# A change to a kernel

A Trainium2 kernel in raw Bass for eight cores. Each change is traced through the code before it is run; then its result is given, and at the end why.

## The inputs

From the reference program:

~~~python
kernel_name = 'mk_seq_preln_d1_jaxref_1024_43f8e2'
~~~

The reference program's inputs, by name, type and shape, before any split over the cores:

~~~text
L0_attn_x: float32 [8, 2048, 1024]
L0_attn_Wq: float32 [8, 16, 1024, 64]
L0_attn_bq: float32 [8, 16, 64]
L0_attn_Wk: float32 [8, 16, 1024, 64]
L0_attn_bk: float32 [8, 16, 64]
L0_attn_Wv: float32 [8, 16, 1024, 64]
L0_attn_bv: float32 [8, 16, 64]
L0_attn_Wo: float32 [8, 1024, 1024]
L0_attn_bo: float32 [8, 1024]
L0_attn_ln1_s: float32 [8, 1024]
L0_attn_ln1_b: float32 [8, 1024]
L0_attn_W1: float32 [8, 1024, 4096]
L0_attn_b1: float32 [8, 4096]
L0_attn_W2: float32 [8, 4096, 1024]
L0_attn_b2: float32 [8, 1024]
L0_attn_ln2_s: float32 [8, 1024]
L0_attn_ln2_b: float32 [8, 1024]
L0_ffn_norm_g: float32 [1024]
L0_ffn_norm_b: float32 [1024]
L0_ffn_slot_g: float32 [1024]
L0_ffn_slot_b: float32 [1024]
L0_ffn_scale: float32 [1]
L0_ffn_slot_embeds: float32 [16, 64, 1024]
L0_ffn_Wg: float32 [16, 1024, 2048]
L0_ffn_bg: float32 [16, 2048]
L0_ffn_Wu: float32 [16, 1024, 2048]
L0_ffn_bu: float32 [16, 2048]
L0_ffn_Wd: float32 [16, 2048, 1024]
L0_ffn_bd: float32 [16, 1024]
~~~

## The kernel

This version passes the check below. Parts that the changes do not touch are left out, as marked.

~~~python
import numpy as np
import concourse.bass as bass
import concourse.mybir as mybir
from concourse.bass_utils import run_bass_kernel_spmd
from contextlib import ExitStack
F32 = mybir.dt.float32
BF16 = mybir.dt.bfloat16
AF = mybir.ActivationFunctionType
ALU = mybir.AluOpType
AX = mybir.AxisListType
P, D, S = 128, 1024, 2048
DC, FC, NSUB = 8, 32, 8
NT, T = 4, 512
NEXP, SLOT, ES = 16, 64, 1024
# ... lines 15 to 17 left out
NSLOT = 12
EBLK = 384
ESLOT = 8
BCOLS = 104
B_BQ, B_BK, B_BV, B_BO, B_B1, B_B2 = 0, 8, 16, 24, 32, 64
B_L1S, B_L1B, B_L2S, B_L2B = 72, 80, 88, 96
C_SK, C_SKV, C_SUMK, C_SUMKV, C_KV = 0, 32, 64, 72, 80
# ... lines 25 to 35 stand in the diff
DOWN = ([(c, t) for c in range(DC) for t in (0, 1)],
        [(c, t) for c in range(6) for t in (2, 3)] + [(6, 2), (7, 2), (6, 3), (7, 3)],
        [(c, t) for t in (2, 3) for c in range(DC)])
def layer_units(i):
    for c, t in KVQ:
        for kind in "kvq":
            yield kind, i, c, t
    for t in range(NT):
# ... lines 44 to 56 left out
_in = {}
for _u, _x in enumerate(UNITS):
# ... lines 59 to 66 left out
for _x in UNITS:
    _kind = "o" if _x[0] == "d" else _x[0]
# ... lines 69 to 72 left out
        for j, kind in ((1, "k"), (2, "v"), (0, "q")):
# ... lines 74 to 88 left out
LAST = 2 * NSUB
# ... lines 90 to 95 left out
def tile_no(n, t):
    if n >= LAST:
        return 4 * LAST + 2 + END_TILES.index((n, t))
    return 4 * n + t + (4 if n < 0 else 2)
# ... lines 100 to 129 left out
for _n in range(1, LAST + 1):
    _kind, _i = ("o", (_n - 1) // 2) if _n % 2 else ("d", _n // 2 - 1)
    for _t in range(NT):
# ... lines 133 to 141 left out
        if _n < LAST or _t < 2:
            _prev = max(_prev + 8, later(AT[(_kind, _i, 7, _t)] + summed(_n), 24))
# ... lines 144 to 146 left out
        _list.sort(key=lambda x: pair_no(*x))
S0 = next(u for u in ROWS if ROWS[u] == (LAST, 0))
# ... lines 149 to 221 stand in the diff
    wblk = nc.dram_tensor("wblk", [NSUB * NBLK, P, 1024], F32, kind="ExternalInput").ap()
    bblob = nc.dram_tensor("bblob", [P, NSUB * BCOLS], F32, kind="ExternalInput").ap()
    ident = nc.dram_tensor("ident", [P, P], F32, kind="ExternalInput").ap()
# ... lines 225 to 234 stand in the diff
        CONSTS = st.enter_context(nc.sbuf_tensor("consts", [P, 112], F32))
        IDENTB = st.enter_context(nc.sbuf_tensor("identb", [P, P], BF16))
        IDENTF = st.enter_context(nc.sbuf_tensor("identf", [P, P], F32))
        FCONST = st.enter_context(nc.sbuf_tensor("fconst", [P, 48], F32))
        XB = st.enter_context(nc.sbuf_tensor("xb", [P, DC * S], BF16))
        H = st.enter_context(nc.sbuf_tensor("h", [P, DC * S], F32))
        RING = st.enter_context(nc.sbuf_tensor("ring", [P, NSLOT * 1024], BF16))
        YB = st.enter_context(nc.sbuf_tensor("yb", [P, 4 * T], F32))
        SQ = st.enter_context(nc.sbuf_tensor("sq", [P, 4 * T], BF16))
        XP = st.enter_context(nc.sbuf_tensor("xp", [P, 2 * T], BF16))
        R = st.enter_context(nc.sbuf_tensor("rstd", [P, T], F32))
        MR = st.enter_context(nc.sbuf_tensor("mrstd", [P, T], F32))
        BIAS = st.enter_context(nc.sbuf_tensor("bias", [P, NSUB * BCOLS], F32))
        ONES = st.enter_context(nc.sbuf_tensor("ones", [P, P], BF16))
# ... lines 249 to 254 stand in the diff
            return CONSTS[:, c:c + 1]
        ST3 = STREAM.ap().rearrange("p (c s) -> p c s", c=DC)
        def mm(te, out, w, x, start, stop):
            return te.matmul(out, w, x, start=start, stop=stop, skip_group_check=True)
        ld_se, ld_b, ld_id, ld_fc, st_se = sem("ld_se"), sem("ld_b"), sem("ld_id"), sem("ld_fc"), sem("st_se")
        ld_x = [sem(f"ld_x{t}") for t in range(NT)]
# ... lines 261 to 268 stand in the diff
        a_g, v_r, a_sqp, v_xp, a_h = sem("a_g"), sem("v_r"), sem("a_sqp"), sem("v_xp"), sem("a_h")
        a_row, v_row, v_app, a_xb, v_aff = sem("a_row"), sem("v_row"), sem("v_app"), sem("a_xb"), sem("v_aff")
        a_x0, v_x0, a_xn = sem("a_x0"), sem("v_x0"), sem("a_xn")
        p_m, p_blk = sem("p_m"), sem("p_blk")
        v_x, a_x, v_mx, a_e, v_es, v_t, a_t = (sem("v_x"), sem("a_x"), sem("v_mx"), sem("a_e"), sem("v_es"),
                                               sem("v_t"), sem("a_t"))
        v_s, a_s, v_mb, a_f, v_fs, v_c = sem("v_s"), sem("a_s"), sem("v_mb"), sem("a_f"), sem("v_fs"), sem("v_c")
        a_gl, v_gu, v_gt, a_eo, v_y = sem("a_gl"), sem("v_gu"), sem("v_gt"), sem("a_eo"), sem("v_y")
# ... lines 277 to 296 left out
        def xb(c, t):
            return XB[:, c * S + t * T: c * S + (t + 1) * T]
        def sums(t, j):
            return XBF3[:, 4 * j:4 * j + 4, t * 256:(t + 1) * 256].rearrange("p (c h) s -> p c h s", h=2)
        def quarters(x):
            return x.rearrange("p c (h s) -> p c h s", h=2)
# ... lines 303 to 316 stand in the diff
            return bank.ap().bitcast(BF16)[:, 0:1024]
# ... lines 318 to 326 stand in the diff
                if x[1] < 12:
                    return a_x, x[1] + 1
                return (a_x, 13 + (x[1] - 12) // 2) if x[1] % 2 else (v_x, (x[1] - 12) // 2 + 1)
            if kind == "a":
                return a_e, 4 * x[1] + x[2] + 1
# ... lines 332 to 338 stand in the diff
                return v_c, x[1] + 1
            if kind in "gu":
                return (a_gl if kind == "g" else v_gu), 4 * x[1] + x[2] + 1
# ... lines 342 to 354 stand in the diff
            return two(SQ, pair_no(n, t, p) % 2)
        def xp_sum(n, t, p):
# ... lines 357 to 359 left out
            return XP[:, (k % 2) * T:(k % 2 + 1) * T].unsqueeze(1)
# ... lines 361 to 365 left out
        def msq_bank(t):
            return PB[4 + 2 * (t % 2)]
        def mean_bank(t):
            return PB[5 + 2 * (t % 2)]
        XI3 = ximg.rearrange("p (c s) -> p c s", c=DC)
# ... lines 371 to 406 stand in the diff
            for b in range(len(BLOCKS)):
                if b >= NSLOT:
                    gp.wait_ge(p_u, DONE[b - NSLOT] + 1)
# ... lines 410 to 415 stand in the diff
                te.wait_ge(v_xp, 4 * r + 4)
                te.wait_ge(v_row, 2 * BANK_TILE[r] + 2)
                mm(te, msq_bank(t)[:, 0:T], ONES[:], XP[:, T:2 * T], True, True)
                mm(te, mean_bank(t)[:, 0:T], ONES[:], XP[:, 0:T], True, True).then_inc(p_stat, 4)
# ... lines 420 to 422 left out
            if p == 0 and tile_no(n, t) >= 2:
                te.wait_ge(v_row, 2 * BANK_TILE[tile_no(n, t)] + 2)
# ... lines 425 to 431 left out
        def pe_layers(te):
# ... lines 433 to 442 left out
            for u in range(NU):
# ... lines 444 to 483 left out
                else:
                    for q in range(4):
                        alone = i == NSUB - 1 and t >= 2
                        w = block((kind, i, t if alone else t - t % 2, c, q), alone or t % 2 == 0)
                        for j in range(8):
# ... lines 489 to 493 left out
                            last = mm(te, bank, w[:, j * P:(j + 1) * P], h1(fc, t), fc == 0, fc == FC - 1)
# ... lines 495 to 505 left out
        def pe_experts(te):
            te.wait_ge(v_id, 1)
            def free(x):
                for b in BEFORE[x]:
                    kind = b[0]
                    if kind == "n":
                        te.wait_ge(v_row, 2 * tile_no(LAST + 1, b[1]) + 2)
# ... lines 513 to 516 left out
            for x in PARTS:
                kind = x[0]
                if x == ("x", 8):
# ... lines 520 to 528 stand in the diff
                    k = x[1]
                    te.wait_ge(a_xn, 8 * (k // 4) + 8)
                    for dc in range(DC):
                        last = te.transpose(half_bf(bank, dc), XB[:, dc * S + k * P: dc * S + (k + 1) * P], IDENTB[:])
                elif kind == "a":
                    _, eb, t = x
                    if eb == 0 and t == 0:
                        te.wait_ge(ld_s2, 16)
                    for dc in range(DC):
                        last = mm(te, bank[:, 0:T], HBF[:, HB_SE + dc * ES + eb * P: HB_SE + dc * ES + (eb + 1) * P],
                                  xb(dc, t), dc == 0, dc == DC - 1)
                elif kind == "t":
                    _, eb, h = x
                    te.wait_ge(v_es, 3 * eb + 3)
                    for k in range(8):
# ... lines 544 to 558 stand in the diff
                        last = mm(te, bank[:, 0:T], XB[:, dc * S + k * P: dc * S + (k + 1) * P],
                                  HBF[:, HB_SE + dc * ES + h * T: HB_SE + dc * ES + (h + 1) * T], dc == 0, dc == DC - 1)
                elif kind == "c":
                    k = x[1]
                    te.wait_ge(v_fs, 3 * k + 3)
                    for p in range(8):
                        last = te.transpose(half_bf(bank, p), e_tokens(k)[:, p * P:(p + 1) * P], IDENTB[:])
# ... lines 566 to 578 stand in the diff
                                last = mm(te, bank[e * SLOT:(e + 1) * SLOT, 0:T], RING[:, o:o + SLOT],
# ... lines 580 to 622 stand in the diff
                ac.wait_ge(v_x0, 8 * t + 2 * p + 2)
            elif n > 0:
                ac.wait_ge(v_r, residual_no(n, t, p) + 1)
            if summed(n):
# ... lines 627 to 629 left out
                if p == 1:
                    ac.wait_ge(p_stat, 4 * tile_no(n, 0))
                if add_no(n, t, p) >= 2:
                    ac.wait_ge(v_ss, add_no(n, t, p) - 1)
# ... lines 634 to 646 left out
        def act_rstd(ac, n, t):
            r = tile_no(n, t)
            ac.wait_ge(v_row, 2 * r + 1)
            if n == LAST + 1:
                ac.activation(R[:], R[:], AF.Ln, bias=ccol(C_EPS2), scale=1.0 + EPS_TOP).then_inc(a_row, 1)
            else:
                ac.activation(R[:], R[:], AF.Ln, bias=ccol(C_EPST if n <= 0 else C_EPSS)).then_inc(a_row, 1)
            ac.wait_ge(a_row, 3 * r + 2)
            ac.activation(R[:], R[:], AF.Exp, scale=-0.5).then_inc(a_row, 1)
        def act_xb(ac, n, t, c):
            ac.wait_ge(v_app, 4 * tile_no(n, t) + 2 * (c // 4) + 2)
            src = tile_of(n, t, c, c + 1)
            if n < 0:
                o = 16384 + c * ES + t * T
                if c == 0 and t == 0:
                    ac.wait_ge(v_sg, 2)
# ... lines 663 to 668 stand in the diff
                ac.activation(XB3[:, c:c + 1, t * T:(t + 1) * T], src, AF.Identity, bias=bcol(i, b + c),
                              scale=bcol(i, s + c)).then_inc(a_xb, 1)
        def act_x0(ac, t, c):
# ... lines 672 to 674 left out
            ac.activation(x, x, AF.Identity, bias=bcol(NSUB - 1, B_L2B + c)).then_inc(a_x0, 1)
        def act_xn(ac, t, c):
            if c == 0:
                ac.wait_ge(v_x0, (16, 16, 24, 32)[t])
            ac.wait_ge(v_app, 4 * tile_no(LAST + 1, t) + 2 * (c // 4) + 2)
            tmp = TMP3 if t == 2 else YB4
            ac.activation(halves(XB3[:, c:c + 1, t * T:(t + 1) * T]), tmp[:, c % 4:c % 4 + 1], AF.Identity,
                          bias=FCONST[:, FC_NB + c:FC_NB + c + 1],
# ... lines 683 to 787 left out
        def act_experts(ac):
# ... lines 789 to 803 left out
            act_rstd(ac, LAST + 1, 3)
            for k in range(8, 12):
# ... lines 806 to 813 stand in the diff
                    eb = x[1]
                    ac.wait_ge(v_mx, 5 * eb + 5)
                    if eb >= 2:
                        ac.wait_ge(p_m, PART[("t", eb - 2, 1)] + 1)
                    for t in range(NT):
                        ac.activation(e_slots(eb)[:, t * T:(t + 1) * T], PB[BANK[("a", eb, t)]][:, 0:T], AF.Exp,
                                      bias=ccol(C_NM + eb % 2),
# ... lines 821 to 854 stand in the diff
                ve.wait_ge(v_x0, 8 * t + 2 * p + 2)
            if (n, t) == (LAST + 1, 2):
                ve.wait_ge(v_x0, 24)
            elif k >= 2:
                ve.wait_ge(p_stat, k - 1)
            ve.tensor_tensor(xp_sum(n, t, p), tile_of(n, t, 2 * p, 2 * p + 1),
                             tile_of(n, t, 2 * p + 1, 2 * p + 2), ALU.add).then_inc(v_xp, 1)
        def dve_sum(ve, n, t, p):
            if p == 1:
                ve.tensor_tensor(sums(t, 0), quarters(xpair(t, 0)), quarters(xpair(t, 1)), ALU.add).then_inc(v_xs, 1)
            elif p > 1:
                ve.wait_ge(v_xs, xs_no(n, t, p - 1) + 1)
                ve.tensor_tensor(sums(t, 0), sums(t, 0), quarters(xpair(t, p)), ALU.add).then_inc(v_xs, 1)
# ... lines 868 to 939 left out
        def dve_att(ve, i, c, hf):
# ... lines 941 to 944 left out
            ve.scalar_tensor_tensor(HBF[:, c * S + hf * 1024: c * S + hf * 1024 + 1024],
                                    hcols(H_QF[c % 3] + 1024 * hf, 1024), ccol(C_KV + c),
                                    hcols(H_Z + 1024 * hf, 1024), ALU.mult, ALU.mult).then_inc(v_att, 1)
        def dve_layers(ve):
            ve.memset(ccol(C_EPST), EPS_TOP)
            ve.memset(ccol(C_EPSS), EPS_SUB)
            ve.memset(ccol(C_EPS2), EPS_TOP * EPS_TOP)
            ve.memset(ONES[:], 1.0 / D).then_inc(v_one, 1)
            ve.wait_ge(ld_fc, 16)
            ve.tensor_scalar(CONSTS[:, C_SG:C_SG + 8], FCONST[:, FC_SG:FC_SG + 8], FCONST[:, FC_SCALE:FC_SCALE + 1],
                             None, ALU.mult).then_inc(v_sg, 1)
            ve.tensor_scalar(CONSTS[:, C_SB:C_SB + 8], FCONST[:, FC_SB:FC_SB + 8], FCONST[:, FC_SCALE:FC_SCALE + 1],
# ... lines 957 to 962 stand in the diff
            for k, (n, t) in enumerate(FIRST):
                if k + 1 < len(FIRST):
# ... lines 965 to 975 left out
            for u in range(NU):
# ... lines 977 to 979 left out
                if kind == "k":
                    ve.wait_ge(a_k, NTH[x] + 1)
                    ve.scalar_tensor_tensor(hcols(H_E1), hcols(H_E1), 1.0, hcols(H_R1), ALU.min, ALU.add,
                                            accum_out=ccol(C_SK + 4 * c + t)).then_inc(v_kf, 1)
                elif kind == "v":
                    ve.wait_ge(p_u, u + 1)
                    ve.wait_ge(v_kf, NTH[x] + 1)
                    ve.scalar_tensor_tensor(hcols(H_R1), hcols(H_E1), 1.0, bank, ALU.mult, ALU.mult,
                                            accum_out=ccol(C_SKV + 4 * c + t)).then_inc(v_v, 1)
# ... lines 989 to 1059 left out
        def dve_experts(ve):
# ... lines 1061 to 1072 left out
            def scale_slots(eb):
                ve.wait_ge(a_e, 4 * eb + 4)
                ve.reduce_sum(ccol(C_S1 + eb % 2), CONSTS[:, C_SM + 4 * (eb % 2):C_SM + 4 * (eb % 2) + 4],
                              axis=AX.X).then_inc(v_es, 1)
                ve.wait_ge(v_es, 3 * eb + 1)
                ve.reciprocal(ccol(C_RS + eb % 2), ccol(C_S1 + eb % 2)).then_inc(v_es, 1)
                ve.wait_ge(v_es, 3 * eb + 2)
# ... lines 1080 to 1098 stand in the diff
                    ve.tensor_copy(HBF[:, o:o + D], eight(bank)).then_inc(v_x, 1)
                elif kind == "a":
                    _, eb, t = x
                    ve.wait_ge(p_m, m + 1)
# ... lines 1103 to 1141 stand in the diff
                    ve.wait_ge(a_gl, n + 1)
                    if n >= 4:
                        ve.wait_ge(p_m, PART[("r", x[1] - 1, x[2] // 2)] + 1)
                    ve.tensor_tensor(SQ[:, x[2] * T:(x[2] + 1) * T], (MR if n % 2 else R)[:], bank[:, 0:T],
                                     ALU.mult).then_inc(v_gu, 1)
                elif kind == "r":
                    _, p, h = x
                    ve.wait_ge(p_m, m + 1)
                    ve.tensor_copy(YBB[:, h * 1024:(h + 1) * 1024], eight(bank)).then_inc(v_gt, 1)
                elif kind == "y":
                    _, n, c, t = x
# ... lines 1153 to 1159 stand in the diff
            pe_experts(te)
        def scalar(ac):
# ... lines 1162 to 1184 left out
def prep_blobs(inp):
    f32 = np.float32
    blobs = {}
# ... lines 1188 to 1197 left out
    for i in range(NSUB):
# ... lines 1199 to 1206 left out
        img[:, B_L1B:B_L1B + 8] = _colimg(np.asarray(inp["L0_attn_ln1_b"][i], f32))
        img[:, B_L2S:B_L2S + 8] = _colimg(np.asarray(inp["L0_attn_ln2_s"][i], f32))
        img[:, B_L2B:B_L2B + 8] = _colimg(np.asarray(inp["L0_attn_ln2_b"][i], f32))
        bs.append(img)
    blobs["bblob"] = np.concatenate(bs, axis=1)
    blobs["ident"] = np.eye(P, dtype=f32)
    se = np.asarray(inp["L0_ffn_slot_embeds"], f32).reshape(ES, D)
# ... lines 1214 to 1225 stand in the diff
    fcb[:, FC_NG:FC_NG + 8] = _colimg(np.asarray(inp["L0_ffn_norm_g"], f32))
    fcb[:, FC_NB:FC_NB + 8] = _colimg(np.asarray(inp["L0_ffn_norm_b"], f32))
# ... lines 1228 to 1241 stand in the diff
    blobs = prep_blobs(inputs)
    nc = build_nc()
    in_maps = []
    for c in range(8):
        m = dict(blobs)
        m["ximg"] = _img_fm(np.ascontiguousarray(x[c]))
        in_maps.append(m)
# ... lines 1249 to 1254 left out
~~~

## The check

Each version is built for the chip and then run in the instruction-level simulator with its race detector on. The run must end, and the outputs must be finite and agree with the reference within bounds. A version can fail by a data race, a semaphore race, a deadlock, NaN or inf, wrong values, a read of memory that it has not written, or a refusal by the build. The simulator fills memory that was never written with NaN and refuses most reads of bytes that still belong to an earlier tile.

## Change 1, to the kernel above

~~~diff
--- before.py
+++ after.py
@@ -25,11 +25,12 @@
 C_EPST, C_EPSS, C_EPS2 = 88, 89, 90
 C_SG, C_SB = 91, 99
 C_MX, C_NM, C_SM, C_S1, C_RS = 0, 8, 16, 24, 26
-C_MXB, C_NMB, C_SMB, C_S1B, C_RSB = 32, 36, 40, 44, 46
-FC_NG, FC_NB, FC_SG, FC_SB, FC_SCALE = 0, 8, 16, 24, 32
+C_MXB, C_NMB, C_SMB, C_S1B, C_RSB = 32, 40, 44, 52, 56
+FC_NG, FC_NB, FC_SG, FC_SB, FC_SCALE, FC_M1, FC_M2 = 0, 8, 16, 24, 32, 40, 41
 H_Z, H_E0, H_R0, H_E1, H_R1 = 12288, 14336, 14848, 15360, 15872
 H_QF = (8192, 10240, 6144)
-HB_DT, HB_EO, HB_SE, HB_XT, HB_EW = 0, 0, 8192, 16384, 16384
+HB_EO, HB_DT, HB_SE, HB_XT, HB_EW = 0, 4096, 8192, 16384, 16384
+EMOVE = 192
 RB_SL, RB_E = 0, 8192
 KVQ = [(0, 0), (0, 1), (1, 0), (1, 1), (2, 0), (2, 1), (0, 2), (1, 2), (2, 2), (0, 3), (1, 3), (2, 3)]
 KVQ += [(c, t) for c in range(3, DC) for t in range(NT)]
@@ -149,73 +150,88 @@
 S2 = AT[("d", NSUB - 1, 0, 2)]
 S3 = AT[("d", NSUB - 1, 0, 3)]
 GROUPS = ((0, 1, 2, 3), (4, 5, 6), (7,))
+YS = [("y", n, c, t) for n in range(2) for t in range(NT) for c in range(DC)]
+YS += [("y", 2, 4 * q + c, t) for q in range(2) for t in range(NT) for c in range(4)]
+YAT = {6: (0, 5, 5, 4, 5, 5, 4, 4), 7: (4, 6, 6, 6, 5, 5, 8, 8)}
+def beside(p):
+    at = [[] for _ in range(8)]
+    if p < 4:
+        e1, e2 = 2 * p + 1, 2 * p + 2
+        if p > 0:
+            at[0] += [("t", 2 * p, 0), ("t", 2 * p, 1)]
+            at[1] += [("s", 2 * p, 0), ("s", 2 * p, 1)]
+        at[1] += [("a", e1, 0)]
+        at[2] += [("a", e1, t) for t in (1, 2, 3)]
+        at[3] += [("t", e1, 0), ("t", e1, 1), ("r", p, 1), ("s", e1, 0), ("s", e1, 1)]
+        for j in range(4):
+            at[4 + j] += [("a", e2, j)] if p < 3 else [("b", j, 0), ("b", j, 1)]
+        return at
+    if p == 4:
+        order = (("c0", "c1", "b4"), ("c2", "c3", "b5"), ("c4", "b6"), ("c5", "c6"), ("b7",), ("b8",), ("b9",), ("b10",))
+    elif p == 5:
+        order = (("c7", "c8", "b11"), ("c9", "c10", "b12"), ("c11", "b13"), ("c12", "c13"), ("b14",), ("b15",), (), ())
+    else:
+        order = (("c14", "c15"),) if p == 6 else ()
+    for j, names in enumerate(order):
+        for name in names:
+            k = int(name[1:])
+            at[j] += [("c", k)] if name[0] == "c" else [("b", k, 0), ("b", k, 1)]
+    if p >= 6:
+        for j in range(8):
+            k = 32 * (p - 6) + sum(YAT[p][:j])
+            at[j] += YS[k:k + YAT[p][j]]
+    at[3].append(("r", p, 1))
+    return at
 def expert_units():
     for k in range(12):
         yield "x", k
     for t in range(3):
         yield "a", 0, t
-    for k in range(12, 16):
+    for k in (12, 13):
         yield "x", k
-    for eb in range(8):
-        for t in range(3 if eb == 0 else 0, NT):
-            yield "a", eb, t
-        if eb > 0:
-            yield "t", eb - 1, 0
-            yield "t", eb - 1, 1
-        if eb == 4:
-            for dc in range(DC):
-                yield "s", 0, dc
-    for h in range(2):
-        yield "b", 0, h
-    for h in range(2):
-        yield "t", 7, h
-    for dc in range(DC):
-        yield "s", 1, dc
-    ys = [("y", n, c, t) for n in range(2) for t in range(NT) for c in range(DC)]
-    done = 0
+    yield "a", 0, 3
+    for k in (14, 15):
+        yield "x", k
+    for kind in "ts":
+        for h in range(2):
+            yield kind, 0, h
     for p in range(NEXP // 2):
-        for j in range(4):
-            yield "g", p, j
-            yield "u", p, j
-            if j == 2:
-                yield "r", p, 0
-            if p < 4:
-                k = 4 * p + j + 1
-                if k < 16:
-                    yield "b", k, 0
-                    yield "b", k, 1
-                yield "c", k - 1
-            for _ in range({4: 4, 5: 4, 7: 8}.get(p, 0)):
-                yield ys[done]
-                done += 1
-        yield "r", p, 1
-        yield "w", p
-    for t in range(NT):
-        for c in range(DC):
-            yield "y", 2, c, t
+        at = beside(p)
+        for j in range(8):
+            if j < 4:
+                yield "g", p, j
+                yield "u", p, j
+                if j == 2:
+                    yield "r", p, 0
+            else:
+                yield "w", p, (j - 4) // 2, j % 2
+            yield from at[j]
+    yield from YS[80:]
 PARTS = list(expert_units())
-PART = {x: k for k, x in enumerate(PARTS)}
+PART = {x: k for k, x in enumerate(x for x in PARTS if x[0] != "w" or x[3] == 1)}
 BANK = {}
 BEFORE = {}
 _in = {0: UNITS[NU - 4], 1: UNITS[NU - 3], 2: UNITS[NU - 2], 3: UNITS[NU - 1],
        4: ("n", 2), 5: ("n", 2), 6: ("n", 3), 7: ("n", 3)}
 _in.update({UBANK[_u]: UNITS[_u] for _u in range(NU - 4, NU)})
-_turn = {"main": 0, "six": 0}
+_turn = 0
 for _x in PARTS:
-    if _x[0] == "x" and _x[1] >= 12:
-        BANK[_x] = (3, 4, 5, 3)[_x[1] - 12]
-    elif _x[0] in "as":
-        BANK[_x] = _turn["six"] % 6
-        _turn["six"] += 1
-    elif _x[0] in "xbguy":
-        BANK[_x] = _turn["main"] % 4
-        _turn["main"] += 1
+    _kind = _x[0]
+    if _kind == "x":
+        BANK[_x] = _x[1] % 4 if _x[1] < 12 else 4 + _x[1] % 2
+    elif _kind == "a":
+        BANK[_x] = _x[2]
+    elif _kind == "b":
+        BANK[_x] = 2 * (_x[1] % 2) + _x[2]
+    elif _kind == "y":
+        BANK[_x] = _turn % 4
+        _turn += 1
     else:
-        BANK[_x] = {"t": 6 + _x[-1], "c": 4, "r": 5, "w": 6}[_x[0]]
-    BEFORE[_x] = [_in[BANK[_x]]] + ([_in[7]] if _x[0] == "w" else [])
+        BANK[_x] = {"g": 4, "u": 5, "t": 6 + _x[-1], "s": 6 + _x[-1], "r": 6 + _x[-1], "c": 6 + _x[1] % 2,
+                    "w": 6 + _x[2] if _kind == "w" else 0}[_kind]
+    BEFORE[_x] = [] if _kind == "w" and _x[3] == 1 else [_in[BANK[_x]]]
     _in[BANK[_x]] = _x
-    if _x[0] == "w":
-        _in[7] = _x
+YNO = {_x: k for k, _x in enumerate(x for x in PARTS if x[0] == "y")}
 def build_nc():
     nc = bass.Bass("TRN2", target_bir_lowering=False)
     ximg = nc.dram_tensor("ximg", [P, DC * S], F32, kind="ExternalInput").ap()
@@ -225,10 +241,12 @@
     seimg = nc.dram_tensor("seimg", [P, DC * ES], F32, kind="ExternalInput").ap()
     ewblk = nc.dram_tensor("ewblk", [EBLK, P, 2048], F32, kind="ExternalInput").ap()
     fcb = nc.dram_tensor("fcb", [P, 48], F32, kind="ExternalInput").ap()
-    bgimg = nc.dram_tensor("bgimg", [P, 1024], F32, kind="ExternalInput").ap()
-    bdimg = nc.dram_tensor("bdimg", [P, 512], F32, kind="ExternalInput").ap()
+    bgimg = nc.dram_tensor("bgimg", [P, 2560], F32, kind="ExternalInput").ap()
+    selimg = nc.dram_tensor("selimg", [P, 1024], F32, kind="ExternalInput").ap()
     ewb = nc.dram_tensor("ewb", [EBLK, P, 2048], BF16).ap()
     seb = nc.dram_tensor("seb", [P, DC * ES], BF16).ap()
+    bgb = nc.dram_tensor("bgb", [P, 2560], BF16).ap()
+    xsp = nc.dram_tensor("xsp", [P, DC * 1024], F32).ap()
     y = nc.dram_tensor("y", [P, DC * S], F32, kind="ExternalOutput").ap()
     with ExitStack() as st:
         STREAM = st.enter_context(nc.sbuf_tensor("stream", [P, DC * S], F32))
@@ -249,6 +267,7 @@
         PB = [st.enter_context(nc.psum_tensor(f"pb{j}", [P, T], F32)) for j in range(8)]
         HBF = H.ap().bitcast(BF16)
         XBF = XB.ap().bitcast(F32)
+        SBF = STREAM.ap().bitcast(BF16)
         def sem(name):
             return st.enter_context(nc.semaphore(name))
         def ccol(c):
@@ -261,8 +280,9 @@
         ld_w = [sem(f"ld_w{j}") for j in range(NSLOT)]
         ld_r = [sem(f"ld_r{t}") for t in range(NT)]
         ld_c, ld_s2, ld_bg, ld_bd, st_y = sem("ld_c"), sem("ld_s2"), sem("ld_bg"), sem("ld_bd"), sem("st_y")
-        ld_e = [sem(f"ld_e{j}") for j in range(ESLOT)]
-        v_id, v_sel, v_xs, v_ss = sem("v_id"), sem("v_sel"), sem("v_xs"), sem("v_ss")
+        st_bg, ld_sel, st_x, ld_rx = sem("st_bg"), sem("ld_sel"), sem("st_x"), sem("ld_rx")
+        ld_e = [sem(f"ld_e{j}") for j in range(2 * ESLOT)]
+        v_id, v_tab, v_xs, v_ss = sem("v_id"), sem("v_tab"), sem("v_xs"), sem("v_ss")
         v_one, v_sg, p_u, p_stat = sem("v_one"), sem("v_sg"), sem("p_u"), sem("p_stat")
         a_k, a_q, v_kf, v_v, v_qf = sem("a_k"), sem("a_q"), sem("v_kf"), sem("v_v"), sem("v_qf")
         v_sum, a_z, v_att = sem("v_sum"), sem("a_z"), sem("v_att")
@@ -303,14 +323,21 @@
         def ring(b):
             return RING[:, (b % NSLOT) * 1024:(b % NSLOT + 1) * 1024]
         def ew(b):
+            if b < EMOVE:
+                return SBF[:, (b % ESLOT) * 4096:(b % ESLOT) * 4096 + 2048]
             return HBF[:, HB_EW + (b % ESLOT) * 2048:HB_EW + (b % ESLOT + 1) * 2048]
+        def loaded(b):
+            if b < EMOVE:
+                return ld_e[b % ESLOT], 16 * (b // ESLOT + 1)
+            return ld_e[ESLOT + b % ESLOT], 16 * ((b - EMOVE) // ESLOT + 1)
         def two(buf, j):
             return buf[:, j * 2 * T:(j + 1) * 2 * T].rearrange("p (c s) -> p c s", c=2)
         FIRST = [(-1, 0), (-1, 1)] + [(0, t) for t in range(NT)]
-        BGT = RING[:, 10240:12288].bitcast(F32)
-        BDT = XP.ap().bitcast(F32)
-        SEL = YB[:, 1024:2048]
         YBB = YB.ap().bitcast(BF16)
+        BGT = YBB[:, 2048:4096]
+        BDT = BIAS.ap().bitcast(BF16)[:, 0:T]
+        SEL = XP
+        TAB, RAW, REST = XB[:, 0:2560], XBF[:, 2048:4608], XBF[:, 4608:7168]
         def half_bf(bank, k):
             return bank.ap().bitcast(BF16)[:, k * P:(k + 1) * P]
         def eight(bank):
@@ -318,9 +345,9 @@
         def e_slots(eb):
             return RING[:, RB_E + (eb % 2) * 2048:RB_E + (eb % 2 + 1) * 2048]
         def e_tokens(k):
-            return RING[:, RB_E + (k % 2) * 1024:RB_E + (k % 2 + 1) * 1024]
+            return RING[:, RB_E + (k % 4) * 1024:RB_E + (k % 4 + 1) * 1024]
         def pair_rows(q, p):
-            return SEL[32 * q:32 * q + 16, p * P:(p + 1) * P]
+            return SEL[64 * q:64 * q + 48, p * P:(p + 1) * P]
         def emptied_part(x):
             kind = x[0]
             if kind == "x":
@@ -332,7 +359,7 @@
             if kind == "t":
                 return (a_t if x[2] else v_t), x[1] + 1
             if kind == "s":
-                return (a_s if x[2] % 2 else v_s), 4 * x[1] + x[2] // 2 + 1
+                return (a_s if x[2] else v_s), x[1] + 1
             if kind == "b":
                 return a_f, 2 * x[1] + x[2] + 1
             if kind == "c":
@@ -342,13 +369,16 @@
             if kind == "r":
                 return v_gt, 2 * x[1] + x[2] + 1
             if kind == "w":
-                return a_eo, 2 * x[1] + 2
-            return v_y, 32 * x[1] + 8 * x[3] + x[2] + 1
+                return a_eo, 2 * x[1] + x[2] + 1
+            return v_y, YNO[x] + 1
         def dispatch(eb, h):
-            d3 = HBF[:, HB_DT:HB_DT + 16 * T].rearrange("p (k e) -> p k e", k=16)
-            return d3[:, 8 * h:8 * h + 8, (eb % 4) * P:(eb % 4 + 1) * P]
-        def slots(eh, dc):
-            return RING[:, RB_SL + dc * ES + eh * T:RB_SL + dc * ES + (eh + 1) * T]
+            o = HB_DT + (eb % 2) * 2048 + h * 1024
+            return HBF[:, o:o + 1024]
+        def slots(eb, h):
+            s3 = RING[:, RB_SL:RB_SL + DC * ES].rearrange("p (c s) -> p c s", c=DC)
+            return s3[:, 4 * h:4 * h + 4, eb * P:(eb + 1) * P]
+        def four(bank):
+            return bank[:, 0:T].rearrange("p (c s) -> p c s", c=4)
         def sq_pair(n, t, p):
             if (n, t) == (LAST + 1, 2):
                 return XB3[:, 2 * p:2 * p + 2, 3 * T:4 * T]
@@ -371,36 +401,52 @@
         def sync(sy):
             sy.dma_start(out=FCONST[:], in_=fcb).then_inc(ld_fc, 16)
             sy.dma_start(out=IDENTF[:], in_=ident).then_inc(ld_id, 16)
+            sy.dma_start(out=RAW, in_=bgimg).then_inc(ld_bg, 16)
             sy.dma_start(out=H[:, 0:DC * ES], in_=seimg).then_inc(ld_se, 16)
             for t in range(NT):
                 sy.dma_start(out=ST3[:, :, t * T:(t + 1) * T], in_=XI3[:, :, t * T:(t + 1) * T]).then_inc(ld_x[t], 16)
             sy.dma_start(out=BIAS[:], in_=bblob).then_inc(ld_b, 16)
+            sy.wait_ge(v_tab, 4)
+            sy.dma_start(out=bgb, in_=TAB).then_inc(st_bg, 16)
             sy.wait_ge(a_xb, 16)
             sy.dma_start(out=seb, in_=HBF[:, 16384:16384 + DC * ES]).then_inc(st_se, 16)
             sy.wait_ge(p_u, AT[("f", NSUB - 1, FC - 1, 1)] + 1)
             sy.dma_start(out=x0_tile(0), in_=XI3[:, :, 0:T]).then_inc(ld_r[0], 16)
             sy.wait_ge(v_x0, 8)
             sy.dma_start(out=x0_tile(1), in_=XI3[:, :, T:2 * T]).then_inc(ld_r[1], 16)
+            sy.wait_ge(v_x0, 16)
+            sy.dma_start(out=xsp.rearrange("p (c s) -> p c s", c=DC), in_=ST3[:, :, 0:2 * T]).then_inc(st_x, 16)
             sy.wait_ge(p_u, AT[("f", NSUB - 1, FC - 1, 3)] + 1)
             sy.dma_start(out=x0_tile(2), in_=XI3[:, :, 2 * T:3 * T]).then_inc(ld_r[2], 16)
             sy.wait_ge(p_u, NU)
             sy.dma_start(out=x0_tile(3), in_=XI3[:, :, 3 * T:4 * T]).then_inc(ld_r[3], 16)
             sy.wait_ge(st_se, 16)
             sy.dma_start(out=HBF[:, HB_SE:HB_SE + DC * ES], in_=seb).then_inc(ld_s2, 16)
-            sy.wait_ge(p_m, PART[("t", 7, 1)] + 1)
-            sy.dma_start(out=BGT, in_=bgimg).then_inc(ld_bg, 16)
-            sy.dma_start(out=BDT, in_=bdimg).then_inc(ld_bd, 16)
+            sy.wait_ge(st_x, 16)
+            sy.wait_ge(v_app, 4 * tile_no(LAST + 1, 1) + 4)
             sy.wait_ge(ld_c, 16 * EBLK)
-            sy.wait_ge(p_m, PART[("s", 1, DC - 1)] + 1)
             for b in range(EBLK):
-                if b >= ESLOT:
+                if b == ESLOT:
+                    sy.wait_ge(st_bg, 16)
+                    sy.wait_ge(a_xn, 32)
+                    sy.dma_start(out=BGT, in_=bgb[:, 0:2048]).then_inc(ld_bd, 16)
+                    sy.dma_start(out=BDT, in_=bgb[:, 2048:2560]).then_inc(ld_bd, 16)
+                if b == EMOVE:
+                    sy.wait_ge(p_m, PART[("s", 7, 1)] + 1)
+                if b == EMOVE + ESLOT:
+                    sy.wait_ge(p_blk, EMOVE)
+                    sy.dma_start(out=ST3[:, :, 0:2 * T],
+                                 in_=xsp.rearrange("p (c s) -> p c s", c=DC)).then_inc(ld_rx, 16)
+                if b >= ESLOT and not EMOVE <= b < EMOVE + ESLOT:
                     sy.wait_ge(p_blk, b - ESLOT + 1)
-                sy.dma_start(out=ew(b), in_=ewb[b]).then_inc(ld_e[b % ESLOT], 16)
-            for t in range(NT):
-                sy.wait_ge(v_y, 64 + 8 * (t + 1))
-                sy.dma_start(out=y.rearrange("p (c s) -> p c s", c=DC)[:, :, t * T:(t + 1) * T],
-                             in_=ST3[:, :, t * T:(t + 1) * T]).then_inc(st_y, 16)
-            sy.wait_ge(st_y, 16 * NT)
+                sy.dma_start(out=ew(b), in_=ewb[b]).then_inc(loaded(b)[0], 16)
+            Y3 = y.rearrange("p (c s) -> p c s", c=DC)
+            for q in range(2):
+                for t in range(NT):
+                    sy.wait_ge(v_y, 64 + 16 * q + 4 * (t + 1))
+                    sy.dma_start(out=Y3[:, 4 * q:4 * q + 4, t * T:(t + 1) * T],
+                                 in_=ST3[:, 4 * q:4 * q + 4, t * T:(t + 1) * T]).then_inc(st_y, 16)
+            sy.wait_ge(st_y, 16 * 2 * NT)
         def casts(b):
             return min(EBLK, b * EBLK // BLOCK[("f", NSUB - 1, 0, 0)])
         def gpsimd(gp):
@@ -410,6 +456,8 @@
                 gp.dma_start(out=ring(b), in_=wblk[DRAM[b]]).then_inc(ld_w[b % NSLOT], 16)
                 for e in range(casts(b), casts(b + 1)):
                     gp.dma_start(out=ewb[e], in_=ewblk[e]).then_inc(ld_c, 16)
+            gp.wait_ge(a_xn, 32)
+            gp.dma_start(out=SEL[:], in_=selimg).then_inc(ld_sel, 16)
         def pe_stats(te, n, t, p):
             if summed(n):
                 r = tile_no(n, t)
@@ -520,9 +568,8 @@
                     for p in range(4):
                         pe_stats(te, LAST + 1, 3, p)
                 if x == ("g", 0, 0):
-                    te.wait_ge(ld_bg, 16)
-                    te.wait_ge(ld_bd, 16)
-                    te.wait_ge(v_sel, 4)
+                    te.wait_ge(ld_bd, 32)
+                    te.wait_ge(ld_sel, 16)
                 free(x)
                 bank = PB[BANK[x]]
                 if kind == "x":
@@ -544,15 +591,17 @@
                         last = te.transpose(half_bf(bank, k), e_slots(eb)[:, (8 * h + k) * P:(8 * h + k + 1) * P],
                                             IDENTB[:])
                 elif kind == "s":
-                    _, eh, dc = x
-                    if dc == 0:
+                    _, eb, h = x
+                    if h == 0:
                         te.wait_ge(v_x, 2)
                         te.wait_ge(a_x, 14)
-                        te.wait_ge(v_t, 4 * eh + 4)
-                        te.wait_ge(a_t, 4 * eh + 4)
-                    for k in range(16):
-                        last = mm(te, bank[:, 0:T], HBF[:, HB_XT + k * D + dc * P: HB_XT + k * D + (dc + 1) * P],
-                                  HBF[:, HB_DT + k * T: HB_DT + (k + 1) * T], k == 0, k == 15)
+                        te.wait_ge(v_t, eb + 1)
+                        te.wait_ge(a_t, eb + 1)
+                    for d in range(4):
+                        for k in range(16):
+                            o = HB_XT + k * D + (4 * h + d) * P
+                            last = mm(te, bank[:, d * P:(d + 1) * P], HBF[:, o:o + P],
+                                      dispatch(eb, k // 8)[:, (k % 8) * P:(k % 8 + 1) * P], k == 0, k == 15)
                 elif kind == "b":
                     _, k, h = x
                     for dc in range(DC):
@@ -566,13 +615,13 @@
                 elif kind in "gu":
                     _, p, j = x
                     b0 = p * 48 + j * 8 + (4 if kind == "u" else 0)
-                    if p == 0 and j == 0 and kind == "g":
-                        te.wait_ge(v_s, 8)
-                        te.wait_ge(a_s, 8)
+                    if j == 0 and kind == "g":
+                        te.wait_ge(v_s, p + 1)
+                        te.wait_ge(a_s, p + 1)
                     for hf in range(2):
                         for e in range(2):
                             b = b0 + 2 * hf + e
-                            te.wait_ge(ld_e[b % ESLOT], 16 * (b // ESLOT + 1))
+                            te.wait_ge(*loaded(b))
                         for k in range(4):
                             for e in range(2):
                                 o = RB_SL + (4 * hf + k) * ES + (2 * p + e) * SLOT
@@ -580,43 +629,40 @@
                                           ew(b0 + 2 * hf + e)[:, k * T:(k + 1) * T], hf == 0 and k == 0, False)
                                 if k == 3:
                                     last.then_inc(p_blk, 1)
-                    last = mm(te, bank[:, 0:T], pair_rows(j, p),
-                              BGT[32 * j:32 * j + 16, (T if kind == "u" else 0):(T if kind == "u" else 0) + T], False, True)
+                    o = 1024 * (j // 2) + (T if kind == "u" else 0)
+                    last = mm(te, bank[:, 0:T], pair_rows(j % 2, p),
+                              BGT[64 * (j % 2):64 * (j % 2) + 48, o:o + T], False, True)
                 elif kind == "r":
                     _, p, h = x
                     te.wait_ge(v_gu, 4 * p + 2 * h + 2)
                     for k in range(8):
                         last = te.transpose(half_bf(bank, k), SQ[:, (8 * h + k) * P:(8 * h + k + 1) * P], IDENTB[:])
                 elif kind == "w":
-                    p = x[1]
-                    for q in range(4):
-                        te.wait_ge(v_gt, 2 * p + q // 2 + 1)
-                        for hf in range(2):
-                            b0 = p * 48 + 32 + q * 4 + 2 * hf
+                    _, p, dh, hf = x
+                    te.wait_ge(v_gt, 2 * p + hf + 1)
+                    for q in (2 * hf, 2 * hf + 1):
+                        b0 = p * 48 + 32 + 8 * dh + 2 * q
+                        for e in range(2):
+                            te.wait_ge(*loaded(b0 + e))
+                        for k in range(4):
                             for e in range(2):
-                                te.wait_ge(ld_e[(b0 + e) % ESLOT], 16 * ((b0 + e) // ESLOT + 1))
-                            for k in range(2):
-                                fc = 4 * q + 2 * hf + k
-                                for dh in range(2):
-                                    for e in range(2):
-                                        o = fc * P + e * SLOT
-                                        last = mm(te, PB[6 + dh][e * SLOT:(e + 1) * SLOT, 0:T], YBB[:, o:o + SLOT],
-                                                  ew(b0 + e)[:, k * D + dh * T: k * D + (dh + 1) * T],
-                                                  q == 0 and hf == 0 and k == 0, False)
-                                        if k == 1 and dh == 1:
-                                            last.then_inc(p_blk, 1)
-                    for dh in range(2):
-                        last = mm(te, PB[6 + dh][:, 0:T], pair_rows(dh, p), BDT[32 * dh:32 * dh + 16, :], False, True)
+                                o = (4 * q + k) * P + e * SLOT
+                                last = mm(te, bank[e * SLOT:(e + 1) * SLOT, 0:T], YBB[:, o:o + SLOT],
+                                          ew(b0 + e)[:, k * T:(k + 1) * T], q == 0 and k == 0, False)
+                                if k == 3:
+                                    last.then_inc(p_blk, 1)
+                    if hf == 1:
+                        last = mm(te, bank[:, 0:T], pair_rows(dh, p), BDT[64 * dh:64 * dh + 48, :], False, True)
                 else:
                     _, n, c, t = x
-                    if c == 0 and t == 0:
-                        te.wait_ge(a_eo, 2 * GROUPS[n][-1] + 2)
-                        if n == 0:
-                            te.wait_ge(v_c, 16)
+                    te.wait_ge(a_eo, 2 * GROUPS[n][-1] + (2 if n < 2 or c >= 4 else 1))
+                    if n == 0:
+                        te.wait_ge(v_c, 4 * t + 4)
                     for p in GROUPS[n]:
                         last = mm(te, bank[:, 0:T], HBF[:, HB_EO + p * D + c * P: HB_EO + p * D + (c + 1) * P],
                                   XB[:, p * S + t * T: p * S + (t + 1) * T], p == GROUPS[n][0], p == GROUPS[n][-1])
-                last.then_inc(p_m, 1)
+                if x in PART:
+                    last.then_inc(p_m, 1)
         def act_squares(ac, n, t, p):
             k = pair_no(n, t, p)
             if n == LAST + 1:
@@ -663,6 +709,8 @@
                 ac.activation(HBF[:, o:o + T].unsqueeze(1), src, AF.Identity, bias=ccol(C_SB + c),
                               scale=ccol(C_SG + c)).then_inc(a_xb, 1)
             elif n == 0:
+                if c == 0 and t == 0:
+                    ac.wait_ge(st_bg, 16)
                 ac.activation(XB3[:, c:c + 1, t * T:(t + 1) * T], src, AF.Identity).then_inc(a_xb, 1)
             else:
                 i, s, b = (n - 1) // 2, B_L1S if n % 2 else B_L2S, B_L1B if n % 2 else B_L2B
@@ -806,8 +854,8 @@
                 rows_of(k)
             for c in range(DC):
                 act_xn(ac, 3, c)
-            for m, x in enumerate(PARTS):
-                kind, bank = x[0], PB[BANK[x]]
+            for x in PARTS:
+                m, kind, bank = PART.get(x), x[0], PB[BANK[x]]
                 if kind == "x" and x[1] in (13, 15):
                     rows_of(x[1])
                 elif kind == "a" and x[2] == 3:
@@ -821,34 +869,29 @@
                                       accum_out=ccol(C_SM + 4 * (eb % 2) + t)).then_inc(a_e, 1)
                 elif kind == "t" and x[2] == 1:
                     ac.wait_ge(p_m, m + 1)
-                    ac.activation(dispatch(x[1], 1), eight(bank).rearrange("p (k e) -> p k e", k=8),
-                                  AF.Identity).then_inc(a_t, 1)
-                elif kind == "s" and x[2] % 2:
+                    ac.activation(dispatch(x[1], 1), eight(bank), AF.Identity).then_inc(a_t, 1)
+                elif kind == "s" and x[2] == 1:
                     ac.wait_ge(p_m, m + 1)
-                    ac.activation(slots(x[1], x[2]), bank[:, 0:T], AF.Identity).then_inc(a_s, 1)
+                    ac.activation(slots(x[1], 1), four(bank), AF.Identity).then_inc(a_s, 1)
                 elif kind == "b" and x[2] == 1:
                     k = x[1]
                     ac.wait_ge(v_mb, 3 * k + 3)
-                    if k >= 2:
-                        ac.wait_ge(p_m, PART[("c", k - 2)] + 1)
-                    elif k < 2:
-                        ac.wait_ge(p_m, PART[("t", 6, 1)] + 1)
+                    ac.wait_ge(p_m, PART[("c", k - 4) if k >= 4 else ("t", 7, 1)] + 1)
                     for h in range(2):
                         ac.activation(e_tokens(k)[:, h * T:(h + 1) * T], PB[BANK[("b", k, h)]][:, 0:T], AF.Exp,
-                                      bias=ccol(C_NMB + k % 2),
-                                      accum_out=ccol(C_SMB + 2 * (k % 2) + h)).then_inc(a_f, 1)
+                                      bias=ccol(C_NMB + k % 4),
+                                      accum_out=ccol(C_SMB + 2 * (k % 4) + h)).then_inc(a_f, 1)
                 elif kind == "g":
                     n = 4 * x[1] + x[2]
                     ac.wait_ge(p_m, m + 1)
                     if n >= 2:
                         ac.wait_ge(v_gu, n - 1)
                     ac.activation((MR if n % 2 else R)[:], bank[:, 0:T], AF.Gelu).then_inc(a_gl, 1)
-                elif kind == "w":
-                    p = x[1]
+                elif kind == "w" and x[3] == 1:
+                    _, p, dh, _ = x
                     ac.wait_ge(p_m, m + 1)
-                    for dh in range(2):
-                        o = HB_EO + p * D + dh * T
-                        ac.activation(HBF[:, o:o + T], PB[6 + dh][:, 0:T], AF.Identity).then_inc(a_eo, 1)
+                    o = HB_EO + p * D + dh * T
+                    ac.activation(HBF[:, o:o + T], bank[:, 0:T], AF.Identity).then_inc(a_eo, 1)
         def dve_xp(ve, n, t, p):
             k = pair_no(n, t, p)
             if n == LAST + 1:
@@ -957,6 +1000,14 @@
                              None, ALU.mult).then_inc(v_sg, 1)
             ve.wait_ge(ld_id, 16)
             ve.tensor_copy(IDENTB[:], IDENTF[:]).then_inc(v_id, 1)
+            ve.wait_ge(ld_bg, 16)
+            ve.tensor_copy(TAB, RAW).then_inc(v_tab, 1)
+            ve.wait_ge(v_tab, 1)
+            ve.scalar_tensor_tensor(REST, TAB, FCONST[:, FC_M1:FC_M1 + 1], RAW, ALU.mult, ALU.add).then_inc(v_tab, 1)
+            ve.wait_ge(v_tab, 2)
+            ve.tensor_copy(TAB, REST).then_inc(v_tab, 1)
+            ve.wait_ge(v_tab, 3)
+            ve.scalar_tensor_tensor(TAB, TAB, FCONST[:, FC_M2:FC_M2 + 1], REST, ALU.mult, ALU.add).then_inc(v_tab, 1)
             ve.wait_ge(ld_se, 16)
             for p in range(4):
                 dve_xp(ve, -1, 0, p)
@@ -1080,19 +1131,14 @@
                 ve.tensor_scalar(e_slots(eb), e_slots(eb), ccol(C_RS + eb % 2), None, ALU.mult).then_inc(v_es, 1)
             def scale_tokens(k):
                 ve.wait_ge(a_f, 2 * k + 2)
-                ve.reduce_sum(ccol(C_S1B + k % 2), CONSTS[:, C_SMB + 2 * (k % 2):C_SMB + 2 * (k % 2) + 2],
+                ve.reduce_sum(ccol(C_S1B + k % 4), CONSTS[:, C_SMB + 2 * (k % 4):C_SMB + 2 * (k % 4) + 2],
                               axis=AX.X).then_inc(v_fs, 1)
                 ve.wait_ge(v_fs, 3 * k + 1)
-                ve.reciprocal(ccol(C_RSB + k % 2), ccol(C_S1B + k % 2)).then_inc(v_fs, 1)
+                ve.reciprocal(ccol(C_RSB + k % 4), ccol(C_S1B + k % 4)).then_inc(v_fs, 1)
                 ve.wait_ge(v_fs, 3 * k + 2)
-                ve.tensor_scalar(e_tokens(k), e_tokens(k), ccol(C_RSB + k % 2), None, ALU.mult).then_inc(v_fs, 1)
-            ve.wait_ge(a_xn, 32)
-            for q in range(4):
-                one = IDENTF[32 * q:32 * q + 16, 32 * q:32 * q + 16]
-                ve.tensor_copy(SEL[32 * q:32 * q + 16, :].rearrange("p (e s) -> p e s", e=16),
-                               one.unsqueeze(2).broadcast_to([16, 16, SLOT])).then_inc(v_sel, 1)
-            for m, x in enumerate(PARTS):
-                kind, bank = x[0], PB[BANK[x]]
+                ve.tensor_scalar(e_tokens(k), e_tokens(k), ccol(C_RSB + k % 4), None, ALU.mult).then_inc(v_fs, 1)
+            for x in PARTS:
+                m, kind, bank = PART.get(x), x[0], PB[BANK[x]]
                 if kind == "x" and x[1] in (12, 14):
                     ve.wait_ge(p_m, m + 1)
                     o = HB_XT + x[1] * D
@@ -1103,39 +1149,33 @@
                     if t == 0 and eb >= 2:
                         ve.wait_ge(v_mx, 5 * (eb - 1))
                     ve.reduce_max(ccol(C_MX + 4 * (eb % 2) + t), bank[:, 0:T], axis=AX.X).then_inc(v_mx, 1)
-                    if t == 1 and eb > 0:
-                        scale_slots(eb - 1)
                     if t == 3:
                         ve.wait_ge(v_mx, 5 * eb + 4)
                         ve.reduce_max(ccol(C_NM + eb % 2), CONSTS[:, C_MX + 4 * (eb % 2):C_MX + 4 * (eb % 2) + 4],
                                       axis=AX.X, negate=True).then_inc(v_mx, 1)
-                        if eb == 7:
-                            scale_slots(7)
                 elif kind == "t" and x[2] == 0:
+                    scale_slots(x[1])
                     ve.wait_ge(p_m, m + 1)
-                    ve.tensor_copy(dispatch(x[1], 0), eight(bank).rearrange("p (k e) -> p k e", k=8)).then_inc(v_t, 1)
-                elif kind == "s" and x[2] % 2 == 0:
+                    ve.tensor_copy(dispatch(x[1], 0), eight(bank)).then_inc(v_t, 1)
+                elif kind == "s" and x[2] == 0:
                     ve.wait_ge(p_m, m + 1)
-                    ve.tensor_copy(slots(x[1], x[2]), bank[:, 0:T]).then_inc(v_s, 1)
+                    ve.tensor_copy(slots(x[1], 0), four(bank)).then_inc(v_s, 1)
                 elif kind == "b":
                     _, k, h = x
                     ve.wait_ge(p_m, m + 1)
-                    if h == 0 and k >= 2:
-                        ve.wait_ge(v_mb, 3 * (k - 1))
-                    ve.reduce_max(ccol(C_MXB + 2 * (k % 2) + h), bank[:, 0:T], axis=AX.X).then_inc(v_mb, 1)
+                    if h == 0 and k >= 4:
+                        ve.wait_ge(v_mb, 3 * (k - 3))
+                    ve.reduce_max(ccol(C_MXB + 2 * (k % 4) + h), bank[:, 0:T], axis=AX.X).then_inc(v_mb, 1)
                     if h == 1:
                         ve.wait_ge(v_mb, 3 * k + 2)
-                        ve.reduce_max(ccol(C_NMB + k % 2), CONSTS[:, C_MXB + 2 * (k % 2):C_MXB + 2 * (k % 2) + 2],
+                        ve.reduce_max(ccol(C_NMB + k % 4), CONSTS[:, C_MXB + 2 * (k % 4):C_MXB + 2 * (k % 4) + 2],
                                       axis=AX.X, negate=True).then_inc(v_mb, 1)
-                        if k == 0:
-                            scale_tokens(0)
                 elif kind == "c":
                     k = x[1]
+                    scale_tokens(k)
                     ve.wait_ge(p_m, m + 1)
                     ve.tensor_copy(XB3[:, :, k * P:(k + 1) * P],
                                    eight(bank).rearrange("p (e s) -> p e s", e=8)).then_inc(v_c, 1)
-                    if k + 1 < 16:
-                        scale_tokens(k + 1)
                 elif kind == "u":
                     n = 4 * x[1] + x[2]
                     ve.wait_ge(p_m, m + 1)
@@ -1153,7 +1193,9 @@
                     ve.wait_ge(p_m, m + 1)
                     xo = ST3[:, c, t * T:(t + 1) * T]
                     if n > 0:
-                        ve.wait_ge(v_y, 32 * (n - 1) + 8 * t + c + 1)
+                        ve.wait_ge(v_y, YNO["y", n - 1, c, t] + 1)
+                    elif c == 0 and t == 0:
+                        ve.wait_ge(ld_rx, 16)
                     ve.tensor_tensor(xo, xo, bank[:, 0:T], ALU.add).then_inc(v_y, 1)
         def tensor(te):
             pe_layers(te)
@@ -1214,12 +1256,12 @@
     blobs["seimg"] = _img_fm(se)
     wg = np.asarray(inp["L0_ffn_Wg"], f32).reshape(NEXP // 2, 2, 2, 4, P, 4, T)
     wu = np.asarray(inp["L0_ffn_Wu"], f32).reshape(NEXP // 2, 2, 2, 4, P, 4, T)
-    wd = np.asarray(inp["L0_ffn_Wd"], f32).reshape(NEXP // 2, 2, 4, 2, 2, P, D)
+    wd = np.asarray(inp["L0_ffn_Wd"], f32).reshape(NEXP // 2, 2, 4, 4, P, 2, T)
     ew = np.empty((NEXP // 2, 48, P, 2048), f32)
     gu = ew[:, 0:32].reshape(NEXP // 2, 4, 2, 2, 2, P, 4, T)
     gu[:, :, 0] = wg.transpose(0, 5, 2, 1, 4, 3, 6)
     gu[:, :, 1] = wu.transpose(0, 5, 2, 1, 4, 3, 6)
-    ew[:, 32:48] = wd.transpose(0, 2, 3, 1, 5, 4, 6).reshape(NEXP // 2, 16, P, 2048)
+    ew[:, 32:48] = wd.transpose(0, 5, 2, 1, 4, 3, 6).reshape(NEXP // 2, 16, P, 2048)
     ew[:, 0:32] = gu.reshape(NEXP // 2, 32, P, 2048)
     blobs["ewblk"] = ew.reshape(EBLK, P, 2048)
     fcb = np.zeros((P, 48), f32)
@@ -1228,14 +1270,19 @@
     fcb[:, FC_SG:FC_SG + 8] = _colimg(np.asarray(inp["L0_ffn_slot_g"], f32))
     fcb[:, FC_SB:FC_SB + 8] = _colimg(np.asarray(inp["L0_ffn_slot_b"], f32))
     fcb[:, FC_SCALE] = np.asarray(inp["L0_ffn_scale"], f32).reshape(-1)[0]
+    term = np.arange(P) % 64 // 16
+    fcb[:, FC_M1] = -(term >= 1).astype(f32)
+    fcb[:, FC_M2] = -(term >= 2).astype(f32)
     blobs["fcb"] = fcb
-    bg = np.zeros((4, 32, 1024), f32)
-    bg[:, 0:NEXP, 0:T] = np.asarray(inp["L0_ffn_bg"], f32).reshape(NEXP, 4, T).transpose(1, 0, 2)
-    bg[:, 0:NEXP, T:2 * T] = np.asarray(inp["L0_ffn_bu"], f32).reshape(NEXP, 4, T).transpose(1, 0, 2)
-    blobs["bgimg"] = bg.reshape(P, 1024)
-    bd = np.zeros((4, 32, T), f32)
-    bd[0:2, 0:NEXP] = np.asarray(inp["L0_ffn_bd"], f32).reshape(NEXP, 2, T).transpose(1, 0, 2)
-    blobs["bdimg"] = bd.reshape(P, T)
+    part = np.zeros((2, 4, NEXP, 2560), f32)
+    bg = np.stack([np.asarray(inp[n], f32).reshape(NEXP, 2, 2, T) for n in ("L0_ffn_bg", "L0_ffn_bu")], axis=3)
+    part[:, 0:3, :, 0:2048] = bg.transpose(2, 0, 1, 3, 4).reshape(2, 1, NEXP, 2048)
+    bd = np.asarray(inp["L0_ffn_bd"], f32).reshape(NEXP, 2, T)
+    part[:, 0:3, :, 2048:2560] = bd.transpose(1, 0, 2).reshape(2, 1, NEXP, T)
+    blobs["bgimg"] = part.reshape(P, 2560)
+    sel = np.zeros((2, 4, NEXP, NEXP, SLOT), f32)
+    sel[:, 0:3] = np.eye(NEXP, dtype=f32)[:, :, None]
+    blobs["selimg"] = sel.reshape(P, ES)
     return blobs
 def kernel(**inputs):
     x = np.asarray(inputs["L0_attn_x"], np.float32)
~~~

### Trace

1. Hunks in order.
- Constants: token columns widen to four sets, `FC_M1`/`FC_M2` are added, `HB_EO` goes to 0, `HB_DT` to 4096, `EMOVE = 192`.
- Schedule: `beside`, `YAT`, `expert_units`, `PART` without `w` at hf 0, `BANK`, `BEFORE`, `YNO`.
- DRAM: `bgimg` widens; `selimg`, `bgb`, `xsp` arrive.
- Views and semaphores: `SBF`, two `ew` homes, `loaded`, 16 `ld_e`, `BGT` in YB, `BDT` in BIAS, `SEL` in XP, `TAB`/`RAW`/`REST` in XB, `e_tokens` modulo 4.
- `emptied_part`, `dispatch`, `slots`, `four`.
- sync: bias loads, spill and restore of STREAM, block loads, stores. gpsimd: the `SEL` load.
- PE, ACT and DVE expert bodies, and a DVE bias split at the start.
- Host: `wd` order, bias images.

2. Columns. MXB 32..39, NMB 40..43, SMB 44..51, S1B 52..55, RSB 56..59: disjoint, and below EPST 88. FCONST is 48 wide, so 40 and 41 fit.

3. Bias split. In bf16 columns TAB is 0..2559, RAW is 4096..9215 and REST is 9216..14335, all disjoint and under 16384. RAW is written by the DMA on `ld_bg`, which DVE waits for. Each of the three DVE operations after the first waits on the `v_tab` of its predecessor, which matters because the Trainium skill says a same-engine read after write is unsafe without a semaphore. Values: term 0 gives bf16(raw), term 1 bf16(raw-hi), term 2 raw-hi-mid, term 3 zero. The in-place last operation reads each element where it writes it.
Can ACT overwrite TAB early? The first n=0 write to XB has `ac.wait_ge(st_bg, 16)` at c=0, t=0, the first n=0 tile of `FIRST`; n<0 writes HBF. `st_bg` follows `v_tab` 4, so the reads of RAW and REST are over too.

4. Late homes. `BGT` is YBB 2048..4095; `r` writes YBB 0..2047. Readers of YB as LN scratch end by `a_xn` 32, which sync awaits at b=8 before loading BGT and BDT. BIAS serves the x0 step, which precedes `a_xn` on ACT. `SEL` overwrites XP after `a_xn` 32 on the gpsimd queue, the queue allowed to cast. By then every stats matmul has fed `v_row` and `v_app`. PE waits `ld_bd` 32 (two DMAs of 16, so only both complete it) and `ld_sel` 16 at g(0,0).

5. Bias matmul. Operands are 48 rows starting at partition 0 or 64, bf16 both sides, N=512. Both starts are legal row positions. Rows are half, term, expert; `bg.transpose(2, 0, 1, 3, 4)` gives (j%2, expert, j//2, g/u, T), matching `o = 1024 * (j // 2)` plus T for u. The selector has ones in all three terms, so the three parts sum.

6. Weight blocks in STREAM. Block b<192 occupies f32 columns (b%8)*2048..+1023, which is ST3 channel b%8, tokens 0..1023, exactly what `xsp` saves. The save waits `v_x0` 16; the overwrite waits `st_x` and `v_app` of LAST+1 tile 1. `END_TILES` is left out; tile 0 before tile 1 is implied by the `v_x0` counts but not shown. The apply result lands in YB4 or TMP3, not in STREAM, as `act_xn` shows.
Restore: at b=200 sync waits `p_blk` 192, so PE has consumed blocks 0..191; then `ld_rx`, which DVE awaits at y(0,0,0), the first y. Later y parts follow on the same queue.

7. Load counts. Block 8 waits `p_blk` 1; its semaphore target is 32, and block 0 was already awaited by PE. Blocks 192..199 use separate semaphores with target 16, after `p_m` of s(7,1), the last reader of XT; HBF 16384..32767 holds 8*2048. Block 383 waits `p_blk` 376 with target 16*24. PE order: g, u per j is b0..b0+3 each; w goes dh 0, q 0..3, then dh 1, so indices 32..47 rise. `p_blk` stays consecutive. Cycle? Block 191 waits `p_blk` 184, block 183 being the last of w(3,0,1); s(7,1) sits at j=3 of p=3, before it. Nothing there needs block 192.

8. Banks. x12..x15 alternate 4, 5 after ("n",2); a uses 0..3, b 0..3, g 4, u 5, and t, s, r, c, w use 6, 7. Is a w group disturbed between hf 0 and hf 1? During at[4..7] only a, b or y run, all in 0..3. At j=3, t(e1,·), r(p,1), s(e1,·) chain through emptied waits `v_t`, `a_t`, `v_gt`, `v_s`, `a_s`. s places four groups in one bank, each with a start that clears the bank's bits. The Trainium skill says the clear touches bits, not data, and each group finishes at k=15 before the next starts, so nothing is lost. w at hf 0 carries no `p_m`, and PART omits it, so the numbering agrees; its `BEFORE` at hf 1 is empty because hf 0 did the wait.

9. Expert data. g(p,0) needs `v_s` and `a_s` p+1: s(0) precedes p=0; s(1) is in p=0, s(2) and s(3) in p=1, s(4) and s(5) in p=2, s(6) and s(7) in p=3. `dispatch` alternates two 2048 buffers at 4096..8191; t(eb+2) completes on PE after s(eb). EO for p=4 enters 4096 only after s(7). e_slots reuse waits t(eb-2,1); C_NM reuse is behind `scale_slots(eb-2)`.

10. Tokens. b(k) for k>=4 rewrites set k%4. Order: c0 c1 b4, c2 c3 b5, c4 b6, c5 c6, b7 to b10, c7 c8 b11, c9 c10 b12, c11 b13, c12 c13, b14 b15: c(k-4) always comes first. c(k) overwrites XB token block k after b(k), and all a parts are done by p=3. x12 on PE waits `a_xn` 32, and a(0,3) follows x12, so xb(c,3) is written.

11. Output. YAT sums are 32 and 48. YS[64..79] fall in at[6] and at[7] of p=7, after w(7,0,1), with `a_eo` 15 for c<4; the final 16 wait 16. n=0 waits `v_c` 4t+4. Store thresholds 64+16q+4(t+1) match YS order, and totals are 96. Host `wd` transposed to (p, dh, q, e, P, k, T) equals index 8dh+2q+e.

12. Weighing. No cycle, unordered pair or wrong index was found. The riskiest new access is the weight blocks over STREAM; it is closed by `sy.wait_ge(st_x, 16)` with the `v_app` wait, and by `ld_rx` on the way back. The omitted `END_TILES` and `free` lines leave a small doubt. Forecast: the version should pass.

Verdict before the run: it passes the check (chance of passing: 84 in 100).

### Result

The version passed the check. It also gave the right result on a Trainium2 chip.

## Why change 1 passed

A near version failed with a semaphore race:

~~~text
SemaphoreRace: SP (I-455) increments semaphore 134:ld_e0 from 384 to 400 and is not ordered after PE (I-36135)'s wait for it >= 384, which can be met by SP (I-439) (incremented it to 384) and also by this update: on hardware the wait may pass after either.
~~~

From that version to this one:

~~~diff
--- before.py
+++ after.py
@@ -282,5 +282,5 @@
         ld_c, ld_s2, ld_bg, ld_bd, st_y = sem("ld_c"), sem("ld_s2"), sem("ld_bg"), sem("ld_bd"), sem("st_y")
         st_bg, ld_sel, st_x, ld_rx = sem("st_bg"), sem("ld_sel"), sem("st_x"), sem("ld_rx")
-        ld_e = [sem(f"ld_e{j}") for j in range(ESLOT)]
+        ld_e = [sem(f"ld_e{j}") for j in range(2 * ESLOT)]
         v_id, v_tab, v_xs, v_ss = sem("v_id"), sem("v_tab"), sem("v_xs"), sem("v_ss")
         v_one, v_sg, p_u, p_stat = sem("v_one"), sem("v_sg"), sem("p_u"), sem("p_stat")
@@ -327,4 +327,8 @@
                 return SBF[:, (b % ESLOT) * 4096:(b % ESLOT) * 4096 + 2048]
             return HBF[:, HB_EW + (b % ESLOT) * 2048:HB_EW + (b % ESLOT + 1) * 2048]
+        def loaded(b):
+            if b < EMOVE:
+                return ld_e[b % ESLOT], 16 * (b // ESLOT + 1)
+            return ld_e[ESLOT + b % ESLOT], 16 * ((b - EMOVE) // ESLOT + 1)
         def two(buf, j):
             return buf[:, j * 2 * T:(j + 1) * 2 * T].rearrange("p (c s) -> p c s", c=2)
@@ -436,5 +440,5 @@
                 if b >= ESLOT and not EMOVE <= b < EMOVE + ESLOT:
                     sy.wait_ge(p_blk, b - ESLOT + 1)
-                sy.dma_start(out=ew(b), in_=ewb[b]).then_inc(ld_e[b % ESLOT], 16)
+                sy.dma_start(out=ew(b), in_=ewb[b]).then_inc(loaded(b)[0], 16)
             Y3 = y.rearrange("p (c s) -> p c s", c=DC)
             for q in range(2):
@@ -618,5 +622,5 @@
                         for e in range(2):
                             b = b0 + 2 * hf + e
-                            te.wait_ge(ld_e[b % ESLOT], 16 * (b // ESLOT + 1))
+                            te.wait_ge(*loaded(b))
                         for k in range(4):
                             for e in range(2):
@@ -640,5 +644,5 @@
                         b0 = p * 48 + 32 + 8 * dh + 2 * q
                         for e in range(2):
-                            te.wait_ge(ld_e[(b0 + e) % ESLOT], 16 * ((b0 + e) // ESLOT + 1))
+                            te.wait_ge(*loaded(b0 + e))
                         for k in range(4):
                             for e in range(2):
~~~

The place most easily broken is the switch of weight blocks from STREAM to H at `EMOVE`, 192. Blocks 192 to 199 skip the `p_blk` wait (`not EMOVE <= b < EMOVE + ESLOT`). Beyond the earlier waits of its own queue, the last of which is `p_blk` 184 for block 191, SP holds them only for `PART[("s", 7, 1)] + 1`. That part sits at j = 3 of pair 3, before the w parts that use blocks 176 to 191. SP may therefore load block 192 while PE still waits for block 184.

In the near version both blocks shared `ld_e[b % ESLOT]`. Block 184 has target 16 * (184 // 8 + 1) = 384 and block 192 lifts the count to 400, the values in the message for `ld_e0`. Only every eighth block adds 16 to `ld_e0`, so I-439, which brings it to 384, is the load of block 184, I-455 is that of block 192, and I-36135 is the wait for block 184 in w(3, 1, 0).

`loaded(b)` sends blocks from 192 on to `ld_e[ESLOT + b % ESLOT]`, with targets that start again at 16, so nothing new touches `ld_e0` after 384. From block 200 on the `p_blk` wait orders each reuse again.

The message states the deciding rule: a wait must not be meetable by an update that is ordered neither after it nor after the increments that it counted. The DMA page of the Trainium skill adds that two DMAs in flight on one semaphore can satisfy a wait before the first has landed. The near version on a chip: not run.

The trace in hindsight. The forecast was right. Step 7 decides it, with "Blocks 192..199 use separate semaphores with target 16" and its own finding that s(7,1) "sits at j=3 of p=3, before it". It used that order only to exclude a cycle and did not draw the consequence, that a shared semaphore would race; step 12 ranked the STREAM overwrite as riskiest instead. Step 1 has a slip on which nothing rests: it says that `HB_EO` goes to 0, but it was 0 before, and only `HB_DT` moved. Recounted: 384 for block 183's successor 184, 24 loads on each semaphore of either set, YAT sums 32 and 48, 96 output parts. Step 6 rested on the left-out `END_TILES`, and step 12 adds `free`; the pass settles those doubts for the checker, and the right chip result agrees.

To carry over. When a ring of DMA loads moves to a new home and its first trip skips the wait for consumption, check whether those loads still increment the old slots' semaphores while earlier waits on them are pending.
